# A change to a kernel

A Trainium2 kernel in raw Bass. Each change is traced through the code before it is run; then its result is given, and at the end why.

## The inputs

From the reference program:

~~~python
kernel_name = 'mk_conv_preact_d1_conv_nchw128_r4_14a504'
_drawn_inputs = setup_inputs
def setup_inputs(seed: int=0):
    np.random.seed(seed)
    _w = jnp.asarray
    def _rec_inputs():
        import jax
        import jax.numpy as jnp
        _gk = jax.random.key(seed)
        x = -0.0003957 + 1 * jax.random.normal(jax.random.fold_in(_gk, 1), (32, 32, 56, 56), jnp.float32)
        return x
    x = _rec_inputs()
    def _L0_conv_setup():
        import jax, jax.numpy as jnp
        import numpy as np
        DILATED_KS = (7, 7)
        SCALING = 1.0
        GROUPS = 1
        STRIDE = (1, 1)
        PADDING = (3, 3)
        def construct_kernel(weight, P):
            Hk, Wk = DILATED_KS
            lim_h, lim_w = (Hk // 2, Wk // 2)
            O, Cg, K = weight.shape
            ph = jnp.clip(P[0] * SCALING, -lim_h, lim_h) + lim_h
            pw = jnp.clip(P[1] * SCALING, -lim_w, lim_w) + lim_w
            ih = jnp.floor(ph).astype(jnp.int32)
            iw = jnp.floor(pw).astype(jnp.int32)
            rh = ph - ih
            rw = pw - iw
            cidx = jnp.broadcast_to(jnp.arange(Cg)[:, None], (Cg, K))
            kern = jnp.zeros((O, Cg, Hk, Wk), dtype=weight.dtype)
            corners = [(0, 0, (1 - rh) * (1 - rw)), (0, 1, (1 - rh) * rw), (1, 0, rh * (1 - rw)), (1, 1, rh * rw)]
            for di, dj, frac in corners:
                kern = kern.at[:, cidx, ih + di, iw + dj].add(weight * frac[None], mode='drop')
            return kern
        key = jax.random.key(seed)
        k1, k2, k3, k4 = jax.random.split(key, 4)
        x = jax.random.normal(k1, (32, 32, 56, 56), dtype=jnp.float32)
        weight = jax.random.normal(k2, (32, 32, 9), dtype=jnp.float32) * 0.05
        P = jax.random.normal(k3, (2, 32, 9), dtype=jnp.float32)
        bias = jax.random.normal(k4, (32,), dtype=jnp.float32) * 0.05
        return {'x': x, 'weight': weight, 'P': P, 'bias': bias}
    _L0_conv_all = _L0_conv_setup()
    _L0_conv_in = {k: v for k, v in _L0_conv_all.items() if k in ('weight', 'P', 'bias')}
    del _L0_conv_all
    return {'x': x, 'L0_conv_weight': _L0_conv_in['weight'], 'L0_conv_P': _L0_conv_in['P'], 'L0_conv_bias': _L0_conv_in['bias']}
def setup_inputs(seed=0):
    import zlib
    import numpy as np
    out = dict(_drawn_inputs(seed))
    spreads = {}
    factors = {}
    for name, (base, spread) in spreads.items():
        noise = np.random.default_rng([zlib.crc32(name.encode()), seed]).standard_normal(out[name].shape)
        drawn = base * np.exp(spread * noise) if base else spread * noise
        out[name] = jnp.asarray(drawn.astype(out[name].dtype))
    for name, factor in factors.items():
        out[name] = (out[name] * factor).astype(out[name].dtype)
    return out
~~~

## The kernel

This version passes the check below. Parts that the changes do not touch are left out, as marked.

~~~python
import concourse.bass as bass
from concourse import mybir
from contextlib import ExitStack
BATCH, CH, SIDE = 32, 32, 56
TAPS = 7
POINTS = 9
GROUPS = 4
ROWS = SIDE // GROUPS
PER = 2
UNITS = BATCH // PER
PLANE = ROWS * SIDE
PAD = TAPS // 2
WPAD = 64
QW = SIDE // 4
QS = QW + 1
N = PER * ROWS * QW
SLOTS = ROWS + 1
XLINES = PER * SLOTS
HALF = 64
X_SCALE = 256.0
W_SCALE = 2048.0
EPS = 1e-5
RING = 4
WINDOW = (2, 1, 0, 3)
STREAMS = [(1, 1), (1, 0), (1, 2), (0, 1), (0, 0), (0, 2), (2, 1), (2, 0), (2, 2)]
NS = len(STREAMS)
BATCHES = [(0, 1), (1, 2), (3, 1), (4, 2), (6, 1), (7, 2)]
THIRDS = 3
DIFFS = 4
NORMS = 2
OUTS = 7
NEWTON = 6
DMA = 16
LOAD = PER * GROUPS * DMA
SHIFTS = GROUPS * DMA
CHUNKS = 3
CP = CH * CHUNKS
def build(nc, x, weight, P, bias, out):
    fp32 = mybir.dt.float32
    fp16 = mybir.dt.float16
    i32 = mybir.dt.int32
    ALU = mybir.AluOpType
    ACT = mybir.ActivationFunctionType
    AX = mybir.AxisListType
    ctx = ExitStack()
    with ctx:
        def sb(name, shape, dt):
            return ctx.enter_context(nc.sbuf_tensor(name, shape, dt))
        def ps(name, shape):
            return ctx.enter_context(nc.psum_tensor(name, shape, fp32))
        def sem(name):
            return ctx.enter_context(nc.semaphore(name))
        xraw = sb("xraw", [128, RING * PER, PLANE], fp32)
        junk = sb("junk", [128, 2, PER, PLANE], fp16)
        moments = sb("moments", [128, 2 * PER], fp32)
        ssq = moments[:, 0:PER]
        xsum = moments[:, PER:2 * PER]
        negmean = sb("negmean", [128, PER], fp32)
        var = sb("var", [128, PER], fp32)
# ... lines 60 to 62 left out
        scale = sb("scale", [128, PER], fp32)
# ... lines 64 to 66 left out
        e = sb("e", [128, 3, 2, XLINES, QS], fp32)
        xs = sb("xs", [128, 2, NS, 2, SLOTS, QS, PER], fp16)
        xb = sb("xb", [128, 2, NS, 2, SLOTS, QS, PER], fp16)
        m11 = sb("m11", [128, N], fp32)
        eo = sb("eo", [128, N, 2], fp32)
        part = sb("part", [128, 2, N, 2], fp32)
        result = sb("result", [128, 2, PER * PLANE], fp32)
        wnat = sb("wnat", [CH, CH * POINTS], fp32)
# ... lines 75 to 83 stand in the diff
        kern = sb("kern", [128, 4, 2, 2, HALF], fp32)
# ... lines 85 to 94 stand in the diff
        ps_x = ps("ps_x", [128, 2, 512])
        ps_y = ps("ps_y", [128, 2, 512])
        ps_s = ps("ps_s", [128, 512])
        ps_stat = ps("ps_stat", [128, 512])
# ... lines 99 to 109 stand in the diff
        folded = sem("folded")
        var_ready = sem("var_ready")
        std_ready = sem("std_ready")
# ... lines 113 to 116 left out
        hi_ready = sem("hi_ready")
        lo_ready = sem("lo_ready")
        conv_done = sem("conv_done")
        m11_ready = sem("m11_ready")
        seeded = sem("seeded")
# ... lines 122 to 131 stand in the diff
        edges_zeroed = sem("edges_zeroed")
        hats = sem("hats")
        diag_ready = sem("diag_ready")
# ... lines 135 to 143 stand in the diff
        filt_summed = sem("filt_summed")
        whi_ready = sem("whi_ready")
        wlo_ready = sem("wlo_ready")
        marked = sem("marked")
        block = ctx.enter_context(nc.Block())
        def image(r, m):
            return xraw[:, r * PER + m, :]
# ... lines 151 to 169 stand in the diff
            return QS - 1 if STREAMS[s] in ((1, 1), (1, 2), (2, 1), (2, 2)) else QS
        def stream(s, par, count):
            i, j = STREAMS[s]
            if j != 1:
                return e[:, i].rearrange("p s (m n) q -> p s m (n q)", m=PER)
            src = xn[:, par, 0] if i == 1 else d[:, i // 2]
            return src[:, :, 1:2 * width(s):2].rearrange("p (m n) q -> p m n q", m=PER)
# ... lines 177 to 190 left out
        def two_phases(flat, k):
            return flat.rearrange("p (n k) -> p n k", k=4)[:, :, k::2]
        SUMS = [((1, 2), 0, 1), ((3, 4), 3, 3)]
        PURE = [(0, 4), (1, 7)]
        def filters(n):
            if n == 0:
                return sums4[:, 4:5], slice(0, 1)
# ... lines 198 to 209 stand in the diff
        def _(sp):
            def load(u, r, groups=range(GROUPS)):
                for m in range(PER):
                    for g in groups:
                        fetch(sp, u, r, m, g)
            def store(u, par):
                sp.wait_ge(combined, OUTS * u + OUTS)
                for m in range(PER):
# ... lines 218 to 223 stand in the diff
            load(2, 2)
            load(3, 3)
            with sp.Fori(0, UNITS // RING - 1) as it:
                for h in range(RING):
                    u = it * RING + h
                    sp.wait_ge(seeded, 2 * u + 2)
                    sp.wait_ge(last_group_normalised, NORMS * u + NORMS)
# ... lines 231 to 234 left out
            last_store(sp, 0)
            for par in range(2):
                sp.wait_ge(stored[par], LOAD * (UNITS // 2))
        @block.scalar
        def _(act):
            for m in range(PER):
                for g in (2, 3):
                    fetch(act, 0, 0, m, g)
# ... lines 243 to 252 stand in the diff
                act.wait_ge(negmean_ready, u + 1)
                if not isinstance(u, int) or u > 0:
                    act.wait_ge(folded, var_fold(u - 1))
                for m in range(PER):
                    last = act.activation(junk[:, r % 2, m, :], image(r, m), ACT.Square, bias=negmean[:, m:m + 1],
                                          accum_out=ssq[:, m:m + 1])
                last.then_inc(ssq_ready, 1)
            def root(u):
                act.wait_ge(var_ready, u + 1)
                act.activation(std[:, :], var[:, :], ACT.Sqrt).then_inc(std_ready, 1)
            def normalise(u, r, first=False):
                act.wait_ge(newton, NEWTON * (u + 1))
                if not first:
                    act.wait_ge(differenced, DIFFS * (u - 1))
                    act.wait_ge(hi_ready, NS * (u - 1))
                    act.wait_ge(lo_ready, NS * (u - 1))
                for m in range(PER):
                    act.activation(xn[0:96, r % 2, :, SLOTS * m + 1:SLOTS * m + 1 + ROWS, 1:1 + SIDE // 2],
                                   image(r, m)[0:96, :].rearrange("p (n w k) -> p k n w", n=ROWS, k=2),
                                   ACT.Identity, bias=offset[0:96, m:m + 1],
                                   scale=scale[0:96, m:m + 1]).then_inc(normalised, 1)
            def high(u, par, s, count, first=False):
                if s == 0:
                    act.wait_ge(normalised, NORMS * (u + 1))
                    act.wait_ge(last_group_normalised, NORMS * (u + 1))
                else:
                    act.wait_ge(differenced, DIFFS * u + {1: 1, 3: 2, 4: 3, 6: 2, 7: 4}[s])
                if not first:
                    act.wait_ge(conv_done, NS * (u - 2) + s + count)
                act.activation(halves(par, 0, s, count), stream(s, par, count), ACT.Copy).then_inc(hi_ready, count)
            def middle(u, first=False):
                act.wait_ge(conv_done, NS * u + 1)
                if not first:
                    act.wait_ge(combined, OUTS * (u - 1) + 1)
                act.activation(m11[:, :], bank(0), ACT.Identity, bias=biascol[:, 0:1],
# ... lines 288 to 346 stand in the diff
            for h in range(RING):
                u = UNITS - RING + h
                step(u, h, (u + 3) // RING, u + 1 < UNITS, u + 2 < UNITS, u + 3 < UNITS)
            last_store(act, 1)
        @block.vector
        def _(dve):
# ... lines 353 to 362 stand in the diff
                dve.reciprocal(rinv[:, :], std[:, :]).then_inc(newton, 1)
                dve.wait_ge(newton, k + 1)
                dve.tensor_tensor(rtmp[:, :], rinv[:, :], rinv[:, :], ALU.mult).then_inc(newton, 1)
                dve.wait_ge(newton, k + 2)
                dve.tensor_tensor(rtmp[:, :], rtmp[:, :], var[:, :], ALU.mult).then_inc(newton, 1)
                dve.wait_ge(newton, k + 3)
                dve.tensor_scalar(rtmp[:, :], rtmp[:, :], -0.5 * X_SCALE, 1.5 * X_SCALE,
                                  ALU.mult, ALU.add).then_inc(newton, 1)
# ... lines 371 to 374 left out
                dve.tensor_tensor(scale[:, :], rtmp[:, :], rinv[:, :], ALU.mult).then_inc(newton, 1)
                dve.wait_ge(newton, k + 5)
                dve.tensor_tensor(offset[:, :], scale[:, :], negmean[:, :], ALU.mult).then_inc(newton, 1)
            def less(o, x0, shift, x1):
                dve.tensor_tensor(o, both(x0, shift), both(x1, 0), ALU.subtract).then_inc(differenced, 1)
            def odd_differences(u, par):
                dve.wait_ge(normalised, NORMS * (u + 1))
                dve.wait_ge(last_group_normalised, NORMS * (u + 1))
                less(e[:, 1], xn[:, par, 0, :, 0:2 * QS:2], 2, xn[:, par, 0, :, 1:2 * QS:2])
            def differences(u, par):
                half = 2 * QS + 1
                dve.wait_ge(normalised, NORMS * (u + 1))
                dve.wait_ge(last_group_normalised, NORMS * (u + 1))
                even = xn[:, par, 1, :, 0:half]
                before = bass.AP(tensor=even.tensor, offset=even.offset - 1, ap=even.ap)
                less(d[:, :, :, 0:half], before, 1, xn[:, par, 0, :, 0:half])
            def second_differences(u, i):
                dve.wait_ge(differenced, DIFFS * u + 2)
                less(e[:, i], d[:, i // 2, :, 0:2 * QS:2], 2, d[:, i // 2, :, 1:2 * QS:2])
            def low(u, par, s, count):
                dve.wait_ge(hi_ready, NS * u + s + count)
                dve.tensor_tensor(halves(par, 1, s, count), stream(s, par, count), halves(par, 0, s, count),
                                  ALU.subtract).then_inc(lo_ready, count)
            def add(o, psum, x):
                dve.scalar_tensor_tensor(o, psum, scales[:, 1:2], x, ALU.mult, ALU.add).then_inc(combined, 1)
            def twice(ap):
                return ap.unsqueeze(2).broadcast_to([128, N, 2])
            def outs_0(u):
                dve.wait_ge(conv_done, NS * u + 3)
                dve.wait_ge(m11_ready, u + 1)
                add(eo[:, :, :], pair_of(ps_eo), twice(m11[:, :]))
            def outs_1(u):
                dve.wait_ge(conv_done, NS * u + 4)
                dve.wait_ge(combined, OUTS * u + 1)
                add(part[:, 0], twice(bank(3)), eo[:, :, :])
            def outs_2(u, par, nth):
                dve.wait_ge(conv_done, NS * u + 6)
                dve.wait_ge(combined, OUTS * u + 2)
                dve.wait_ge(stored[par], LOAD * nth)
                for m in range(PER):
                    add(two_phases(result[:, par, PLANE * m:PLANE * (m + 1)], 0), pair_of(ps_x)[:, m::PER],
                        part[:, 0, m::PER])
            def outs_3(u):
                dve.wait_ge(conv_done, NS * u + 7)
                dve.wait_ge(combined, OUTS * u + 1)
                add(part[:, 1], twice(bank(6)), eo[:, :, :])
            def outs_4(u, par):
                dve.wait_ge(conv_done, NS * u + 9)
                dve.wait_ge(combined, OUTS * u + 5)
                for m in range(PER):
                    add(two_phases(result[:, par, PLANE * m:PLANE * (m + 1)], 1), pair_of(ps_y)[:, m::PER],
                        part[:, 1, m::PER])
            def step(u, h, nth, nxt, stats, early):
# ... lines 428 to 454 left out
            dve.memset(zeros[:, :], 0.0).then_inc(zeros_built, 1)
# ... lines 456 to 458 left out
            dve.memset(ones[:, :], 1.0).then_inc(ones_built, 1)
            dve.memset(xn[:, :, :, :, 0:1], 0.0).then_inc(xn_zeroed, 1)
            dve.memset(xn[:, :, :, :, 1 + SIDE // 2:WPAD // 2], 0.0).then_inc(xn_zeroed, 1)
            for par in range(2):
                dve.memset(xn[:, par, :, ::SLOTS, 1:1 + SIDE // 2], 0.0).then_inc(xn_zeroed, 1)
                dve.memset(xn[96:128, par, :, ROWS::SLOTS, 1:1 + SIDE // 2], 0.0).then_inc(xn_zeroed, 1)
            dve.wait_ge(points_loaded, 2 * DMA)
# ... lines 466 to 468 left out
            for a, b, t in ((0, 16, 0), (16, 24, 1)):
                dve.scalar_tensor_tensor(hat[:, :, a:b], pts[:, t, :].unsqueeze(2).broadcast_to([CP, CHUNKS, b - a]),
                                         float(PAD), offs[:, a:b].unsqueeze(1).broadcast_to([CP, CHUNKS, b - a]),
                                         ALU.add, ALU.add).then_inc(hats, 1)
            dve.wait_ge(hats, 3)
            dve.scalar_tensor_tensor(hat[:, :, :], hat[:, :, :], -1.0, hat[:, :, :], ALU.mult, ALU.min
                                     ).then_inc(hats, 1)
            dve.wait_ge(hats, 4)
            dve.tensor_scalar(hat[:, :, :], hat[:, :, :], 1.0, 0.0, ALU.add, ALU.max).then_inc(hats, 1)
# ... lines 478 to 518 stand in the diff
                dve.wait_ge(whi_ready, n + 1)
                src, dst = filters(n)
                dve.tensor_tensor(flat(w[:, 1, dst]), flat(src), flat(w[:, 0, dst]), ALU.subtract
# ... lines 522 to 550 stand in the diff
            for h in range(4):
                u = UNITS - 4 + h
# ... lines 553 to 566 stand in the diff
            pool.memset(own[:, :], 0.0).then_inc(own_built, 1)
            for n in range(CHUNKS):
# ... lines 569 to 598 stand in the diff
                    pool.wait_ge(differenced, DIFFS * (u - 1))
                    pool.wait_ge(hi_ready, NS * (u - 1))
                    pool.wait_ge(lo_ready, NS * (u - 1))
                for m in range(PER):
                    pool.tensor_scalar(xn[96:128, u % 2, :, SLOTS * m:SLOTS * m + ROWS, 1:1 + SIDE // 2],
                                       image(u % RING, m)[96:128, :].rearrange("p (n w k) -> p k n w", n=ROWS, k=2),
                                       scale[96:128, m:m + 1], offset[96:128, m:m + 1], ALU.mult, ALU.add
                                       ).then_inc(last_group_normalised, 1)
# ... lines 607 to 638 stand in the diff
                pe.wait_ge(sum_ready, u + 1)
                pe.wait_ge(negmean_ready, u)
                fold_columns(PER, 2 * PER)
            def variance(u):
                pe.wait_ge(ssq_ready, u + 1)
                fold_columns(0, PER)
            def both_moments(u, mean_too=True):
                pe.wait_ge(ssq_ready, u + 1)
                pe.wait_ge(var_ready, u)
                if mean_too:
# ... lines 649 to 678 stand in the diff
                pe.wait_ge(lo_ready, NS * u + s + 1)
                into = bank(s).rearrange("p (n q) -> p n q", n=ROWS)
                order = [(n, q, t) for n in range(3) for q in range(2 if s < NS - 1 else 1) for t in range(2)]
                fresh = s not in (4, 5, 7, 8)
                for c, (n, q, t) in enumerate(order):
                    if n == 2 and order[c - 1][0] == 1:
                        pe.wait_ge(wlo_ready, FILTER_OF[s])
# ... lines 686 to 691 stand in the diff
                                         moving.rearrange("p n q m -> p n (q m)"),
# ... lines 693 to 699 stand in the diff
                    if s == 2 and not first:
# ... lines 701 to 709 stand in the diff
                    if s == 7:
# ... lines 711 to 717 stand in the diff
            for h in range(4):
                u = UNITS - 4 + h
                step(u, u % 2, u // 2, u + 2 < UNITS, u + 3 < UNITS)
# ... lines 721 to 734 left out
~~~

## The check

Each version is built for the chip and then run in the instruction-level simulator with its race detector on. The run must end, and the outputs must be finite and agree with the reference within bounds. A version can fail by a data race, a semaphore race, a deadlock, NaN or inf, wrong values, a read of memory that it has not written, or a refusal by the build. The simulator fills memory that was never written with NaN and refuses most reads of bytes that still belong to an earlier tile.

## Change 1, to the kernel above

~~~diff
--- before.py
+++ after.py
@@ -75,9 +75,8 @@
         pts = sb("pts", [CP, 2, CHUNKS], fp32)
         offs = sb("offs", [CP, 24], fp32)
         hat = sb("hat", [CP, CHUNKS, 24], fp32)
-        ident = sb("ident", [CH, CH], fp32)
         eye = sb("eye", [128, 128], fp32)
-        fold = sb("fold", [128, 128], fp32)
+        ident = eye[0:CH, 0:CH]
         own = sb("own", [CP, CH], fp32)
         diag = sb("diag", [CP, CHUNKS, 16, CH], fp32)
         cols = sb("cols", [CP, CHUNKS, 8, CH], fp32)
@@ -85,10 +84,11 @@
         sums4 = sb("sums4", [128, 5, 2, 2, HALF], fp32)
         w = sb("w", [128, 2, NS, 2, 2, HALF], fp16)
         wmax = sb("wmax", [CH, 1], fp32)
-        srow = sb("srow", [1, 5], fp32)
+        wmaxes = sb("wmaxes", [CH, 128], fp32)
+        power = sb("power", [128, 2], fp32)
         scales = sb("scales", [128, 3], fp32)
         biascol = sb("biascol", [128, 1], fp32)
-        ones = sb("ones", [1, 128], fp32)
+        ones = sb("ones", [CH, 128], fp32)
         unused = sb("unused", [1, 1], fp32)
         zeros = sb("zeros", [128, 512], fp16)
         ps_eo = ps("ps_eo", [128, 2, 512])
@@ -99,11 +99,13 @@
         var_ps = ps_stat[:, 0:PER]
         mean_ps = ps_stat[:, PER:2 * PER]
         x_loaded = [sem(f"x_loaded_{r}") for r in range(RING)]
+        first_image = sem("first_image")
         stored = [sem("stored_even"), sem("stored_odd")]
         weights_loaded = sem("weights_loaded")
         points_loaded = sem("points_loaded")
         bias_loaded = sem("bias_loaded")
         shifted = [[sem(f"shifted_{'even' if par == 0 else 'odd'}_{b}") for b in range(THIRDS)] for par in range(2)]
+        shifted_pure = [sem(f"shifted_pure_{b}") for b in range(THIRDS)]
         sum_ready = sem("sum_ready")
         negmean_ready = sem("negmean_ready")
         ssq_ready = sem("ssq_ready")
@@ -122,10 +124,8 @@
         combined = sem("combined")
         eye_built = sem("eye_built")
         own_built = sem("own_built")
-        fold_built = sem("fold_built")
         offs_built = sem("offs_built")
         ones_built = sem("ones_built")
-        ident_built = sem("ident_built")
         zeros_built = sem("zeros_built")
         xn_zeroed = sem("xn_zeroed")
         ends_zeroed = sem("ends_zeroed")
@@ -135,9 +135,9 @@
         cols_ready = sem("cols_ready")
         weights_turned = sem("weights_turned")
         wmax_ready = sem("wmax_ready")
-        wmax_row = sem("wmax_row")
-        srow_step = sem("srow_step")
-        scales_in_psum = sem("scales_in_psum")
+        wmax_spread = sem("wmax_spread")
+        wmax_in_psum = sem("wmax_in_psum")
+        power_step = sem("power_step")
         scales_ready = sem("scales_ready")
         kern_in_psum = sem("kern_in_psum")
         kern_ready = sem("kern_ready")
@@ -151,19 +151,22 @@
         def dram_rows(t, u, m, g):
             return t[bass.ds(u * PER + m, 1), :, GROUPS - 1 - g::GROUPS, :].rearrange("m c n w -> (m c) n w")
         def fetch(queue, u, r, m, g):
+            early = isinstance(u, int) and u == 0 and m == 0
             queue.dma_start(image(r, m)[32 * g:32 * g + 32, :].rearrange("c (n w) -> c n w", w=SIDE),
-                            dram_rows(x, u, m, g)).then_inc(x_loaded[r], DMA)
+                            dram_rows(x, u, m, g)).then_inc(first_image if early else x_loaded[r], DMA)
+        def loaded(r, nth):
+            return LOAD * nth + (LOAD // PER if r == 0 else LOAD)
         def mean_fold(u):
-            return (1, 3)[u] if isinstance(u, int) and u < 2 else u + 2
+            return (1, 3, 5)[u] if isinstance(u, int) and u < 3 else u + 3
         def var_fold(u):
-            return 2 if isinstance(u, int) and u == 0 else u + 3
+            return (2, 4)[u] if isinstance(u, int) and u < 2 else u + 4
         def put(queue, u, par, m, g):
             queue.dma_start(dram_rows(out, u, m, g),
                             result[32 * g:32 * g + 32, par, PLANE * m:PLANE * (m + 1)].rearrange(
                                 "c (n w) -> c n w", w=SIDE)).then_inc(stored[par], DMA)
         def last_store(queue, first):
-            queue.wait_ge(combined, OUTS * UNITS)
             for m in range(PER):
+                queue.wait_ge(combined, OUTS * UNITS - 1 + m)
                 for g in (first, first + 2):
                     put(queue, UNITS - 1, (UNITS - 1) % 2, m, g)
         def width(s):
@@ -198,12 +201,12 @@
             if n == 1:
                 return sums4[:, 0:2], slice(1, 3)
             if n == 2:
+                return sums4[:, 2:4], slice(3, 7, 3)
+            if n == 3:
                 return kern[:, 0::2], slice(4, 6)
-            if n == 3:
-                return sums4[:, 2:4], slice(3, 7, 3)
             return kern[:, 1::2], slice(7, 9)
         FILTER_STEPS = 5
-        FILTER_OF = (1, 2, 2, 4, 3, 3, 4, 5, 5)
+        FILTER_OF = (1, 2, 2, 3, 4, 4, 3, 5, 5)
         def flat(ap):
             return ap.rearrange("p s a b c -> p s (a b c)")
         @block.sync
@@ -218,6 +221,7 @@
                     for g in range(GROUPS):
                         put(sp, u, par, m, g)
             load(0, 0, (0, 1))
+            sp.wait_ge(first_image, LOAD // PER)
             load(1, 1)
             sp.dma_start(biascol[:, :], bias.rearrange("(a c b) -> a c b", a=1, b=1)
                          .broadcast_to([GROUPS, CH, 1])).then_inc(bias_loaded, DMA)
@@ -243,10 +247,14 @@
             act.wait_ge(ones_built, 1)
             act.activation(unused[:, :], ones[:, 0:1], ACT.Sqrt)
             def sums(u, r, nth):
-                act.wait_ge(x_loaded[r], LOAD * (nth + 1))
-                if not isinstance(u, int) or u > 0:
+                if isinstance(u, int) and u == 0:
+                    act.wait_ge(first_image, LOAD // PER)
+                else:
+                    act.wait_ge(x_loaded[r], loaded(r, nth))
                     act.wait_ge(folded, mean_fold(u - 1))
                 for m in range(PER):
+                    if m and isinstance(u, int) and u == 0:
+                        act.wait_ge(x_loaded[r], loaded(r, nth))
                     last = act.activation(junk[:, r % 2, m, :], image(r, m), ACT.Identity, accum_out=xsum[:, m:m + 1])
                 last.then_inc(sum_ready, 1)
             def squares(u, r):
@@ -288,59 +296,82 @@
                                scale=scales[:, 1:2]).then_inc(m11_ready, 1)
             def seed(u, r, k, first=False):
                 if first:
-                    act.wait_ge(marked, k + 1)
+                    act.wait_ge(marked, 1)
                 else:
                     act.wait_ge(combined, OUTS * (u - 1) + (4, 7)[k])
                 photo = xraw[:, PER * r:PER * (r + 1), :].rearrange("p m (n k) -> p m n k", k=4)[:, :, :, k::2]
                 act.activation(pair_of((ps_x, ps_y)[k]).rearrange("p (n m) k -> p m n k", m=PER), photo,
                                ACT.Copy, scale=scales[:, 2:3]).then_inc(seeded, 1)
-            def step(u, h, nth, nxt, stats, early, first=False, second=False):
+            def step(u, h, nth, nxt, stats, early):
                 a = 1 - h % 2
                 if nxt:
-                    high(u + 1, a, *BATCHES[0], first=first)
+                    high(u + 1, a, *BATCHES[0])
                 if stats:
                     squares(u + 2, (h + 2) % RING)
                 if nxt:
-                    high(u + 1, a, *BATCHES[1], first=first)
-                middle(u, first)
-                seed(u, h, 0, first)
+                    high(u + 1, a, *BATCHES[1])
+                middle(u)
+                seed(u, h, 0)
                 if early:
                     sums(u + 3, (h + 3) % RING, nth)
                 if nxt:
                     for batch in BATCHES[2:]:
-                        high(u + 1, a, *batch, first=first)
-                seed(u, h, 1, first)
+                        high(u + 1, a, *batch)
+                seed(u, h, 1)
                 if stats:
                     root(u + 2)
                     normalise(u + 2, (h + 2) % RING)
+            def take_filters(t):
+                act.wait_ge(kern_in_psum, 2 * t + 2)
+                act.wait_ge(scales_ready, 3)
+                act.activation(kern[:, :, :, t, :].rearrange("p j q (r o) -> p r (j q) o", r=2),
+                               (ps_eo, ps_x)[t][:, :, 0:256].rearrange("p r (v o) -> p r v o", o=CH),
+                               ACT.Copy, scale=scales[:, 0:1]).then_inc(kern_ready, 1)
+            def filter_high(n):
+                act.wait_ge(filt_summed, (2, 1, 3, 0, 0)[n])
+                act.wait_ge(kern_ready, 2)
+                src, dst = filters(n)
+                act.activation(flat(w[:, 0, dst]), flat(src), ACT.Copy).then_inc(whi_ready, 1)
             sums(0, 0, 0)
             squares(0, 0)
             root(0)
+            take_filters(0)
+            take_filters(1)
             act.wait_ge(xn_zeroed, 6)
             normalise(0, 0, first=True)
-            def filter_high(n):
-                act.wait_ge(filt_summed, (3, 1, 0, 2, 0)[n])
-                act.wait_ge(kern_ready, 2)
-                src, dst = filters(n)
-                act.activation(flat(w[:, 0, dst]), flat(src), ACT.Copy).then_inc(whi_ready, 1)
             act.wait_ge(edges_zeroed, 2)
             high(0, 0, *BATCHES[0], first=True)
             filter_high(0)
+            high(0, 0, *BATCHES[1], first=True)
             filter_high(1)
-            high(0, 0, *BATCHES[1], first=True)
             sums(1, 1, 0)
             filter_high(2)
+            high(0, 0, *BATCHES[2], first=True)
+            high(0, 0, *BATCHES[3], first=True)
+            act.wait_ge(bias_loaded, DMA)
+            middle(0, first=True)
             filter_high(3)
+            squares(1, 1)
+            seed(0, 0, 0, first=True)
+            high(0, 0, *BATCHES[4], first=True)
+            high(0, 0, *BATCHES[5], first=True)
             filter_high(4)
-            for batch in BATCHES[2:]:
-                high(0, 0, *batch, first=True)
-            squares(1, 1)
-            sums(2, 2, 0)
             root(1)
             normalise(1, 1, first=True)
-            act.wait_ge(bias_loaded, DMA)
-            for h in range(RING):
-                step(h, h, (h + 3) // RING, True, True, True, first=h == 0)
+            sums(2, 2, 0)
+            seed(0, 0, 1, first=True)
+            high(1, 1, *BATCHES[0], first=True)
+            high(1, 1, *BATCHES[1], first=True)
+            squares(2, 2)
+            high(1, 1, *BATCHES[2], first=True)
+            high(1, 1, *BATCHES[3], first=True)
+            sums(3, 3, 0)
+            high(1, 1, *BATCHES[4], first=True)
+            high(1, 1, *BATCHES[5], first=True)
+            root(2)
+            normalise(2, 2)
+            for h in range(1, RING):
+                step(h, h, (h + 3) // RING, True, True, True)
             with act.Fori(1, UNITS // RING - 1) as it:
                 for h in range(RING):
                     step(it * RING + h, h, it + (h + 3) // RING, True, True, True)
@@ -353,10 +384,12 @@
             def mean(u):
                 dve.wait_ge(folded, mean_fold(u))
                 dve.wait_ge(newton, NEWTON * u)
-                dve.tensor_copy(negmean[:, :], mean_ps).then_inc(negmean_ready, 1)
+                dve.tensor_scalar(negmean[:, :], mean_ps, -1.0 / (SIDE * SIDE), None, ALU.mult
+                                  ).then_inc(negmean_ready, 1)
             def spread(u):
                 dve.wait_ge(folded, var_fold(u))
-                dve.tensor_scalar(var[:, :], var_ps, -1.0, EPS, ALU.mult, ALU.add).then_inc(var_ready, 1)
+                dve.tensor_scalar(var[:, :], var_ps, 1.0 / (SIDE * SIDE), EPS, ALU.mult, ALU.add
+                                  ).then_inc(var_ready, 1)
             def rstd(u, first=False):
                 dve.wait_ge(std_ready, u + 1)
                 k = NEWTON * u
@@ -478,41 +511,37 @@
             dve.wait_ge(weights_loaded, DMA)
             dve.tensor_reduce(wmax[:, :], wnat[:, :], AX.X, ALU.max, apply_absolute_value=True
                               ).then_inc(wmax_ready, 1)
+            dve.wait_ge(wmax_ready, 1)
+            dve.tensor_scalar(wmaxes[:, :], ones[:, :], wmax[:, 0:1], None, ALU.mult).then_inc(wmax_spread, 1)
             dve.wait_ge(hats, 5)
             dve.wait_ge(own_built, 1 + CHUNKS)
             dve.wait_ge(weights_turned, 1)
             for k in range(CHUNKS):
+                if k == 2:
+                    mean(0)
                 dve.tensor_tensor(diag[:, k], hat[:, k, 0:16].unsqueeze(2).broadcast_to([CP, 16, CH]),
                                   own[:, :].unsqueeze(1).broadcast_to([CP, 16, CH]), ALU.mult
                                   ).then_inc(diag_ready, 1)
                 dve.tensor_tensor(cols[:, k], ps_s[0:CP, CH * k:CH * k + CH].unsqueeze(1).broadcast_to([CP, 8, CH]),
                                   hat[:, k, 16:24].unsqueeze(2).broadcast_to([CP, 8, CH]), ALU.mult
                                   ).then_inc(cols_ready, 1)
-            mean(0)
-            dve.wait_ge(wmax_row, 1)
-            dve.tensor_reduce(srow[:, 0:1], ps_stat[0:1, 8:8 + CH], AX.X, ALU.max).then_inc(srow_step, 1)
-            dve.wait_ge(srow_step, 1)
-            dve.tensor_scalar(srow[:, 1:2], srow[:, 0:1], 2.0 ** -60, None, ALU.max).then_inc(srow_step, 1)
-            dve.wait_ge(srow_step, 2)
-            dve.tensor_scalar(srow[:, 0:1].bitcast(i32), srow[:, 1:2].bitcast(i32), 0x7F800000, None,
-                              ALU.bitwise_and).then_inc(srow_step, 1)
-            dve.wait_ge(srow_step, 3)
-            dve.reciprocal(srow[:, 1:2], srow[:, 0:1]).then_inc(srow_step, 1)
-            dve.wait_ge(srow_step, 4)
-            dve.tensor_scalar(srow[:, 2:3], srow[:, 1:2], W_SCALE, None, ALU.mult).then_inc(srow_step, 1)
-            dve.tensor_scalar(srow[:, 3:4], srow[:, 0:1], 1.0 / (W_SCALE * X_SCALE), None,
-                              ALU.mult).then_inc(srow_step, 1)
-            dve.tensor_scalar(srow[:, 4:5], srow[:, 1:2], W_SCALE * X_SCALE, None, ALU.mult).then_inc(srow_step, 1)
-            dve.wait_ge(scales_in_psum, 1)
-            dve.tensor_copy(scales[:, :], ps_s[:, 128:131]).then_inc(scales_ready, 1)
-            dve.wait_ge(scales_ready, 1)
+            dve.wait_ge(wmax_in_psum, 1)
+            dve.tensor_reduce(power[:, 0:1], ps_y[:, 0, 0:CH], AX.X, ALU.max).then_inc(power_step, 1)
+            dve.wait_ge(power_step, 1)
+            dve.tensor_scalar(power[:, 1:2], power[:, 0:1], 2.0 ** -60, None, ALU.max).then_inc(power_step, 1)
+            dve.wait_ge(power_step, 2)
+            dve.tensor_scalar(power[:, 0:1].bitcast(i32), power[:, 1:2].bitcast(i32), 0x7F800000, None,
+                              ALU.bitwise_and).then_inc(power_step, 1)
+            dve.wait_ge(power_step, 3)
+            dve.reciprocal(power[:, 1:2], power[:, 0:1]).then_inc(power_step, 1)
+            dve.wait_ge(power_step, 4)
+            dve.tensor_scalar(scales[:, 0:1], power[:, 1:2], W_SCALE, None, ALU.mult).then_inc(scales_ready, 1)
+            dve.tensor_scalar(scales[:, 1:2], power[:, 0:1], 1.0 / (W_SCALE * X_SCALE), None,
+                              ALU.mult).then_inc(scales_ready, 1)
+            dve.tensor_scalar(scales[:, 2:3], power[:, 1:2], W_SCALE * X_SCALE, None, ALU.mult
+                              ).then_inc(scales_ready, 1)
             spread(0)
             rstd(0, first=True)
-            for t, pair in enumerate((ps_eo, ps_x)):
-                dve.wait_ge(kern_in_psum, 2 * t + 2)
-                dve.tensor_scalar(kern[:, :, :, t, :].rearrange("p j q (r o) -> p r (j q) o", r=2),
-                                  pair[:, :, 0:256].rearrange("p r (v o) -> p r v o", o=CH),
-                                  scales[:, 0:1], None, ALU.mult).then_inc(kern_ready, 1)
             def filter_sum(n, o, a, b):
                 dve.tensor_tensor(flat(o), flat(a), flat(b), ALU.add).then_inc(filt_summed, 1)
             def filter_low(n):
@@ -522,29 +551,47 @@
                                   ).then_inc(wlo_ready, 1)
             dve.wait_ge(kern_ready, 2)
             filter_sum(0, sums4[:, 0:2], kern[:, 0::2], kern[:, 1::2])
-            filter_sum(1, sums4[:, 2:4], kern[:, 0:2], kern[:, 2:4])
             dve.wait_ge(filt_summed, 1)
             filter_sum(2, sums4[:, 4:5], sums4[:, 0:1], sums4[:, 1:2])
+            filter_sum(1, sums4[:, 2:4], kern[:, 0:2], kern[:, 2:4])
             odd_differences(0, 0)
-            differences(0, 0)
             low(0, 0, *BATCHES[0])
             filter_low(0)
             low(0, 0, *BATCHES[1])
+            differences(0, 0)
+            mean(1)
+            second_differences(0, 0)
             filter_low(1)
-            second_differences(0, 0)
+            low(0, 0, *BATCHES[2])
             second_differences(0, 2)
-            mean(1)
-            for batch in BATCHES[2:4]:
-                low(0, 0, *batch)
-            for n in (2, 3, 4):
-                filter_low(n)
-            for batch in BATCHES[4:]:
-                low(0, 0, *batch)
+            low(0, 0, *BATCHES[3])
+            filter_low(2)
+            filter_low(3)
+            outs_0(0)
             spread(1)
+            low(0, 0, *BATCHES[4])
             rstd(1)
+            low(0, 0, *BATCHES[5])
+            filter_low(4)
+            outs_1(0)
+            odd_differences(1, 1)
+            low(1, 1, *BATCHES[0])
+            low(1, 1, *BATCHES[1])
             mean(2)
-            for u in range(2):
-                step(u, u, 0, True, True, True)
+            differences(1, 1)
+            outs_2(0, 0, 0)
+            second_differences(1, 0)
+            second_differences(1, 2)
+            low(1, 1, *BATCHES[2])
+            low(1, 1, *BATCHES[3])
+            outs_3(0)
+            outs_4(0, 0)
+            low(1, 1, *BATCHES[4])
+            low(1, 1, *BATCHES[5])
+            spread(2)
+            rstd(2)
+            mean(3)
+            step(1, 1, 0, True, True, True)
             with dve.Fori(1, UNITS // 2 - 2) as it:
                 for h in range(2):
                     step(it * 2 + h, h, it, True, True, True)
@@ -553,14 +600,16 @@
                 step(u, u % 2, u // 2, u + 1 < UNITS, u + 2 < UNITS, u + 3 < UNITS)
         @block.gpsimd
         def _(pool):
+            pool.dma_start(wnat[:, :], weight.rearrange("o c k -> o (c k)")).then_inc(weights_loaded, DMA)
             for t in range(2):
                 pool.dma_start(pts[:, t, :], P[t:t + 1].rearrange("t c (a k) -> (t c a) k", a=CHUNKS)
                                ).then_inc(points_loaded, DMA)
-            pool.dma_start(wnat[:, :], weight.rearrange("o c k -> o (c k)")).then_inc(weights_loaded, DMA)
-            pool.memset(ident[:, :], 0.0).then_inc(ident_built, 1)
-            pool.wait_ge(ident_built, 1)
-            pool.affine_select(out=ident[:, :], in_=ident[:, :], compare_op=ALU.not_equal, fill=1.0,
-                               base=0, pattern=[[-1, CH]], channel_multiplier=1).then_inc(ident_built, 1)
+            pool.memset(eye[:, :], 0.0).then_inc(eye_built, 1)
+            def diagonal(n, k):
+                pool.wait_ge(eye_built, n)
+                pool.affine_select(out=eye[:, :], in_=eye[:, :], compare_op=ALU.not_equal, fill=1.0,
+                                   base=32 * k, pattern=[[-1, 128]], channel_multiplier=1).then_inc(eye_built, 1)
+            diagonal(1, 0)
             for n in range(8):
                 j, q = n // 2, n % 2
                 pool.memset(offs[:, 16 + n:17 + n], -float(4 * q + j)).then_inc(offs_built, 1)
@@ -569,30 +618,26 @@
                 pool.wait_ge(own_built, n + 1)
                 pool.affine_select(out=own[:, :], in_=own[:, :], compare_op=ALU.not_equal, fill=1.0,
                                    base=-n, pattern=[[-CHUNKS, CH]], channel_multiplier=1).then_inc(own_built, 1)
-            pool.memset(eye[:, :], 0.0).then_inc(eye_built, 1)
-            for n, k in enumerate(range(1 - GROUPS, GROUPS)):
-                pool.wait_ge(eye_built, n + 1)
-                pool.affine_select(out=eye[:, :], in_=eye[:, :], compare_op=ALU.not_equal, fill=1.0,
-                                   base=32 * k, pattern=[[-1, 128]], channel_multiplier=1).then_inc(eye_built, 1)
-            pool.wait_ge(eye_built, 2 * GROUPS)
-            pool.tensor_scalar(fold[:, :], eye[:, :], -1.0 / (SIDE * SIDE), None, ALU.mult).then_inc(fold_built, 1)
+            for n, k in enumerate((-3, -2, -1, 1, 2, 3)):
+                diagonal(n + 2, k)
             for par in range(2):
                 pool.memset(xs[:, par, 0::6, :, :, QS - 1, :].rearrange("p s a n m -> p s (a n) m"), 0.0
                             ).then_inc(edges_zeroed, 1)
             for b in range(THIRDS):
-                pool.memset(xb[:, :, 3 * b + 2, 1, SLOTS - 1], 0.0).then_inc(ends_zeroed, 1)
-            def shift(u, par, b):
-                pool.wait_ge(hi_ready, NS * u + 3 * b + 3)
-                pool.wait_ge(lo_ready, NS * u + 3 * b + 3)
+                pool.memset(xb[:, :, 3 * b:3 * b + 3:2, 1, SLOTS - 1], 0.0).then_inc(ends_zeroed, 1)
+            def shift(u, par, b, first=0, count=3, landed=None):
+                pool.wait_ge(hi_ready, NS * u + 3 * b + first + count)
+                pool.wait_ge(lo_ready, NS * u + 3 * b + first + count)
                 line = QS * PER
-                run = 3 * 2 * SLOTS * line
-                src = xs[:, par, 3 * b:3 * b + 3].rearrange("p s a n q m -> p (s a n q m)")
-                dst = xb[:, par, 3 * b:3 * b + 3].rearrange("p s a n q m -> p (s a n q m)")
+                run = count * 2 * SLOTS * line
+                src = xs[:, par, 3 * b + first:3 * b + first + count].rearrange("p s a n q m -> p (s a n q m)")
+                dst = xb[:, par, 3 * b + first:3 * b + first + count].rearrange("p s a n q m -> p (s a n q m)")
                 for g in (0, 2, 1, 3):
                     past, k = divmod(WINDOW[g] + 2, GROUPS)
                     f = WINDOW.index(k)
                     pool.dma_start(dst[32 * g:32 * g + 32, 0:run - line * past],
-                                   src[32 * f:32 * f + 32, line * past:run]).then_inc(shifted[par][b], DMA)
+                                   src[32 * f:32 * f + 32, line * past:run]
+                                   ).then_inc(shifted[par][b] if landed is None else landed, DMA)
             def normalise(u):
                 pool.wait_ge(newton, NEWTON * (u + 1))
                 if u > 1:
@@ -607,32 +652,36 @@
             pool.wait_ge(ends_zeroed, THIRDS)
             pool.wait_ge(xn_zeroed, 6)
             normalise(0)
-            for u in range(UNITS):
+            for b in range(THIRDS):
+                shift(0, 0, b, 0, 1, shifted_pure[b])
+                if b == 2:
+                    normalise(1)
+                shift(0, 0, b, 1, 2)
+            for u in range(1, UNITS):
                 shift(u, u % 2, 0)
-                if u == 0:
-                    shift(u, u % 2, 1)
                 if u + 1 < UNITS:
                     normalise(u + 1)
-                if u:
-                    shift(u, u % 2, 1)
+                shift(u, u % 2, 1)
                 shift(u, u % 2, 2)
         @block.tensor
         def _(pe):
+            def mark(n):
+                return pe.matmul((ps_x, ps_y)[n // 2 % 2][:, n % 2, 0:N], zeros[:, 0:128], zeros[:, 0:N],
+                                 start=True, stop=True)
             pe.wait_ge(zeros_built, 1)
-            for n in range(8):
-                last = pe.matmul(ps_y[:, n % 2, 0:N], zeros[:, 0:128], zeros[:, 0:N], start=True, stop=True)
-            last.then_inc(marked, 1)
+            for n in range(20):
+                mark(n)
             pe.wait_ge(weights_loaded, DMA)
-            pe.wait_ge(ident_built, 2)
+            pe.wait_ge(eye_built, 2)
             by_point = wnat[:, :].rearrange("o (p k) -> o k p", k=CHUNKS)
             for k in range(CHUNKS):
-                last = pe.matmul(ps_s[0:CP, CH * k:CH * k + CH], by_point[:, k], ident[:, :], start=True, stop=True)
+                last = pe.matmul(ps_s[0:CP, CH * k:CH * k + CH], by_point[:, k], ident, start=True, stop=True)
             last.then_inc(weights_turned, 1)
-            pe.wait_ge(wmax_ready, 1)
-            pe.matmul(ps_stat[0:1, 8:8 + CH], wmax[:, :], ident[:, :], start=True, stop=True).then_inc(wmax_row, 1)
+            pe.wait_ge(wmax_spread, 1)
+            pe.matmul(ps_y[:, 0, 0:CH], wmaxes[:, :], ident, start=True, stop=True).then_inc(wmax_in_psum, 1)
             def fold_columns(a, b):
                 for p in (0, HALF):
-                    last = pe.matmul(ps_stat[p:p + HALF, a:b], fold[:, p:p + HALF], moments[:, a:b],
+                    last = pe.matmul(ps_stat[p:p + HALF, a:b], eye[:, p:p + HALF], moments[:, a:b],
                                      start=True, stop=True)
                 last.then_inc(folded, 1)
             def mean(u):
@@ -649,30 +698,25 @@
                     pe.wait_ge(sum_ready, u + 2)
                     pe.wait_ge(negmean_ready, u + 1)
                 fold_columns(0, 2 * PER if mean_too else PER)
-            pe.wait_ge(ones_built, 1)
+            pe.wait_ge(eye_built, 2 * GROUPS)
             for k in range(CHUNKS):
                 pe.wait_ge(diag_ready, k + 1)
                 pe.wait_ge(cols_ready, k + 1)
-                if k == CHUNKS - 1:
-                    pe.wait_ge(fold_built, 1)
-                    pe.wait_ge(wmax_ready, 1)
-                    mean(0)
                 for n in range(4):
                     last = pe.matmul((ps_eo, ps_x)[n // 2][:, n % 2, 0:256],
                                      diag[:, k, 4 * n:4 * n + 4, :].rearrange("p g c -> p (g c)"),
                                      cols[:, k].rearrange("p v o -> p (v o)"), start=k == 0, stop=k == CHUNKS - 1)
                     if k == CHUNKS - 1:
                         last.then_inc(kern_in_psum, 1)
-            pe.wait_ge(srow_step, 7)
-            pe.matmul(ps_s[:, 128:131], ones[:, :], srow[:, 2:5], start=True, stop=True).then_inc(scales_in_psum, 1)
+                if k == 0:
+                    mean(0)
             variance(0)
             pe.wait_ge(kern_ready, 2)
-            pe.wait_ge(scales_ready, 1)
-            for k in range(2):
-                last = pe.matmul(ps_x[:, k, 0:N], zeros[:, 0:128], zeros[:, 0:N], start=True, stop=True)
+            pe.wait_ge(scales_ready, 3)
+            pe.wait_ge(hi_ready, 1)
+            for n in range(12):
+                last = mark(n)
             last.then_inc(marked, 1)
-            mean(1)
-            both_moments(1)
             def convolve(u, par, s, nth):
                 i, j = STREAMS[s]
                 pe.wait_ge(whi_ready, FILTER_OF[s])
@@ -686,6 +730,11 @@
                     wide = min(QW, width(s) - q)
                     for p, xs_or_xb in ((HALF, xs), (0, xb)):
                         if c == 0 and p == 0 and s % 3 == 0:
+                            if isinstance(u, int) and u == 0:
+                                pe.wait_ge(shifted_pure[s // 3], SHIFTS)
+                            else:
+                                pe.wait_ge(shifted[par][s // 3], SHIFTS * (nth + 1))
+                        if c == 0 and p == 0 and s % 3 == 1 and isinstance(u, int) and u == 0:
                             pe.wait_ge(shifted[par][s // 3], SHIFTS * (nth + 1))
                         moving = xs_or_xb[:, par, s, n % 2, t:t + ROWS, q:q + wide, :]
                         last = pe.matmul(into[p:p + HALF, :, 0:PER * wide], w[:, n // 2, s, q, t, :],
@@ -693,7 +742,7 @@
                                          start=fresh and c == 0, stop=c == len(order) - 1,
                                          skip_group_check=not fresh)
                 last.then_inc(conv_done, 1)
-            def step(u, par, nth, stats, early, first=False):
+            def step(u, par, nth, stats, early, first=False, second=False):
                 for s in range(NS):
                     if s == 0 and not first:
                         pe.wait_ge(combined, OUTS * (u - 1) + 2)
@@ -701,9 +750,17 @@
                         pe.wait_ge(combined, OUTS * (u - 1) + 5)
                     if s == 3:
                         pe.wait_ge(m11_ready, u + 1)
+                    if s == 1 and first:
+                        mean(1)
+                    if s == 1 and second:
+                        both_moments(2)
+                    if s == 4 and first:
+                        variance(1)
+                    if s == 7 and first:
+                        mean(2)
+                    if s == 4 and stats and not first:
+                        both_moments(u + 2, early)
                     if s == 4:
-                        if stats:
-                            both_moments(u + 2, early)
                         pe.wait_ge(seeded, 2 * u + 1)
                     if s == 6:
                         pe.wait_ge(combined, OUTS * u + 1)
@@ -711,7 +768,7 @@
                         pe.wait_ge(seeded, 2 * u + 2)
                     convolve(u, par, s, nth)
             for u in range(2):
-                step(u, u, 0, True, True, first=u == 0)
+                step(u, u, 0, True, True, first=u == 0, second=u == 1)
             with pe.Fori(1, UNITS // 2 - 2) as it:
                 for h in range(2):
                     step(it * 2 + h, h, it, True, True)
~~~

### Trace

1. Hunks in order.
- Allocations: `ident` becomes the view `eye[0:CH, 0:CH]`; `fold` and `srow` go; `wmaxes` and `power` come in; `ones` grows to 32 partitions.
- Semaphores: `first_image`, `shifted_pure`, `wmax_spread`, `wmax_in_psum`, `power_step` come in; `ident_built`, `fold_built` and the `srow` ones go.
- `fetch`, `loaded`, `mean_fold`, `var_fold`, `last_store` are recounted.
- Filters 2 and 3 swap places, in `filters`, `FILTER_OF` and `filter_high`.
- SP waits for `first_image`; ACT splits `sums(0)` and takes the kern evacuation.
- ACT, DVE and PE prologues for units 0 and 1 are interleaved anew.
- `mean`/`spread` carry the 1/(56*56) factor; scales are formed on 128 partitions from `ps_y`.
- Pool builds one `eye` by seven diagonals, the last six later; shifts of unit 0 are split.
- PE marks `ps_x`/`ps_y` 20 + 12 times and reads `eye` for transposes and folds.

2. Load counts. LOAD = 2*4*16 = 128. Image 0 of unit 0 sends four DMAs to `first_image`: 64 = LOAD // PER. Image 1 sends 64 to `x_loaded[0]`, so `loaded(0, 0)` = 64. Unit 4 gives 192 = 64 + 128, the last unit of that slot (12, nth 3) gives 448 = 64 + 384. Other slots use 128*(nth+1). Closed by these sums; each wait asks for the full total of everything issued so far.

3. Fold counts. PE issues mean(0) 1, variance(0) 2, mean(1) 3 at s=1, variance(1) 4 at s=4, mean(2) 5 at s=7. Step 1 issues `both_moments(2)` at s=1, giving 6, and `both_moments(3)` at s=4, giving 7. `mean_fold` gives 1, 3, 5, then 6 for u=3 and 7 for u=4. `var_fold` gives 2, 4, then 6 and 7. They agree, the middle trip too: unit u adds one fold each step.

4. Sign and factor. `eye` holds ones instead of -1/3136. `mean` multiplies by -1/3136, so `negmean` is still minus the mean. `spread` now multiplies the sum of squares by +1/3136 and adds EPS, formerly the minus cancelled the minus. Same values.

5. Scales. `wmaxes[c, p] = wmax[c]` for all 128 p. The matmul with `ident` gives out[p, c] = wmax[c], and the max over 32 columns lands on each partition. `power_step` runs 1 to 4 ahead of each dependent read. The three scales raise `scales_ready` to 3, which PE and ACT await. The bank is `ps_y[:, 0]`; PE writes it again only after `scales_ready` 3, and the reduce precedes that. No bank is touched by two engines at once here.

6. Kern evacuation on ACT: `take_filters(0)` waits for `kern_in_psum` 2 and `scales_ready` 3, `take_filters(1)` for 4. PE marks `ps_x` only after `kern_ready` 2. ScalarE may read PSUM and write SBUF fp32. Legal and ordered.

7. Can the new prologue lock? ACT `middle(0)` needs `conv_done` 1; that needs filter 1 hi/lo, `shifted_pure[0]` = 64 and `shifted[0][0]` = 64 (awaited only at s=1). The pure shift needs hi/lo of stream 0, both issued before. DVE `mean(1)` needs fold 3, which PE issues after stream 0; DVE has done `filter_low(0)` before it. `spread(1)` needs fold 4, after stream 3, which needs filters up to 3: `filter_low(2)` is DVE's third low and precedes. Pool's `normalise(1)` needs newton 12, from `rstd(1)`, fed by ACT `root(1)`, which needs only hi work and filter sums already issued. No cycle appears.

8. Filter swap. `filters(2)` is now `sums4[:, 2:4]` into streams 3 and 6, `filters(3)` is `kern[:, 0::2]` into 4 and 5. `FILTER_OF` has 3 at positions 3 and 6, 4 at 4 and 5. The `filt_summed` order is sums 0, 4:5, 2:4, so `(2, 1, 3, 0, 0)` matches.

9. The shared identity. Who writes `eye[0:32, 0:32]` and when? Pool: `pool.memset(eye[:, :], 0.0)` gives `eye_built` 1, `diagonal(1, 0)` gives 2. Then after the `offs` and `own` work:
`for n, k in enumerate((-3, -2, -1, 1, 2, 3)): diagonal(n + 2, k)`.
Each is `pool.affine_select(out=eye[:, :], in_=eye[:, :], ... base=32 * k, pattern=[[-1, 128]])`, so its output is all 128 by 128 elements, rows 0-31 and columns 0-31 among them. They raise `eye_built` to 3 through 8.

10. Who reads them? PE: `pe.wait_ge(eye_built, 2)`, then three matmuls with `ident` as moving operand into `ps_s`, then, after `wmax_spread` 1, a fourth into `ps_y[:, 0, 0:CH]`. `pe.wait_ge(eye_built, 2 * GROUPS)` (8) comes only after all four. So the reads are ordered behind the first diagonal, but not behind the six rewrites.

11. Does something hold the pool back instead? Between `diagonal(1, 0)` and the last `diagonal(7, 3)` the pool waits only on `own_built` and `eye_built`, both its own. Pool waits for neither `weights_turned` nor `wmax_in_psum`. `weights_loaded` orders the DMA before PE but does not delay pool's selects. `wmax_spread` comes from DVE, whose chain starts with points, `hats` and `weights_loaded`; printed lines give it no wait for `eye_built` 8. DVE waits for `own_built` 4 only after the spread, and that is before the six selects anyway.

12. Do the rewritten values save it? For k other than 0 the block 0-31 by 0-31 meets no cell with p - c + 32k = 0, so each rewrite stores the same values. That makes a wrong result unlikely, but the write and the read of the same bytes remain unordered. Before the change `ident` was its own tensor, finished at `ident_built` 2, so no later write touched it. The Trainium skill's overview page states that engines run in parallel and synchronise only through semaphores, and calls unsynced access to one memory a hazard.

13. Other places. `last_store` waits 7*16 - 1 + m, and `outs_4` issues one add per image, so image 0 is complete at 111. `ends_zeroed` now covers streams 3b and 3b+2, the ends that the split shift leaves unwritten, still 3 increments. `ones` is read by DVE long after its memset, behind the `wmax_ready` wait.

14. Weighing: counts, values and progress hold in steps 2-8 and 13. Steps 9-12 leave PE's reads of `eye[0:32, 0:32]` with no order against six pool writes, on every schedule in the happens-before sense. The forecast is a data race on `eye` in the prologue, before any output is formed.

Verdict before the run: it fails with a data race (chance of passing: 6 in 100).

### Result

The version was refused by the build.

~~~text
AssertionError: activation partition size mismatch: AP[0] has 1 partitions, AP[1] has 32 partitions
  line 789, in kernel: build(nc, *args)
  line 242, in build: @block.scalar
  line 248, in _: act.activation(unused[:, :], ones[:, 0:1], ACT.Sqrt)
~~~

## Trying a fix

The build refuses the ACT warm-up `act.activation(unused[:, :], ones[:, 0:1], ACT.Sqrt)`. AP[0] with 1 partition is `unused`, shaped [1, 1]. AP[1] with 32 is `ones[:, 0:1]`, since the change turned `ones` from [1, 128] into [CH, 128] for `wmaxes` and left this reader as it was. The warm-up needs one element, so its input can be cut to `ones[0:1, 0:1]`. The other printed reader, the `wmaxes` multiply, has 32 partitions on each operand. The refusal came before any run, so it says nothing of steps 9 to 12. The order they found missing is supplied too: PE's first wait on `eye_built` goes from 2 to `2 * GROUPS`, the memset plus seven diagonals, before it reads `ident`.

~~~diff
--- before.py
+++ after.py
@@ -246,5 +246,5 @@
                     fetch(act, 0, 0, m, g)
             act.wait_ge(ones_built, 1)
-            act.activation(unused[:, :], ones[:, 0:1], ACT.Sqrt)
+            act.activation(unused[:, :], ones[0:1, 0:1], ACT.Sqrt)
             def sums(u, r, nth):
                 if isinstance(u, int) and u == 0:
@@ -673,5 +673,5 @@
                 mark(n)
             pe.wait_ge(weights_loaded, DMA)
-            pe.wait_ge(eye_built, 2)
+            pe.wait_ge(eye_built, 2 * GROUPS)
             by_point = wnat[:, :].rearrange("o (p k) -> o k p", k=CHUNKS)
             for k in range(CHUNKS):
~~~

Both activation operands then have one partition. All eight `eye_built` increments precede PE's four reads of `ident`, so no Pool write of `eye` remains after them. Pool reaches count 8 on its own `own_built` and `eye_built` waits, so the stronger wait closes no cycle. No count or space total moves. The remaining risk is a second fault in the rearranged prologue that the refusal hid, perhaps at left-out lines; the printed counts speak for passing. Chance of passing: 82 in 100.

The patched version passed the check.

The run confirms the two edits together; neither ran alone, nor did the patched version on a chip. `ones[0:1, 0:1]` cures the refusal and gives up nothing. The wait for `2 * GROUPS` adds the order that steps 9 to 12 found missing, but gives up the overlap of PE's transposes with the last six selects. A separate `ident` tensor, as before the change, would keep that overlap.

## Why change 1 failed

An activation's input and output have to cover equally many partitions, and the builder compares them as it adds the instruction. The rule comes from the message; the shapes come from the code. Before the change `ones` had one partition, so its full slice matched `unused`.

The second rule is that a write to bytes that another engine reads needs a semaphore order against that read. Before the change `ident` was its own tensor and had no write after `ident_built` 2.

On a chip. The build refuses this version, so no program exists and nothing reaches a chip.

The trace in hindsight. Step 1 noted that "`ones` grows to 32 partitions". Step 13 then closed it with "`ones` is read by DVE long after its memset". That asks only about time and only about the new reader; the old reader on ACT was visited by no step, although its line is printed as context in the diff, next to the altered `sums`, and `unused` is printed with its shape. Step 7 also says that ACT `root(1)` needs only hi work and filter sums already issued; the code gives it `act.wait_ge(var_ready, u + 1)`, so it also needs `spread(1)` and with it fold 4. The same step lists `shifted[0][0]` among the needs of `conv_done` 1; stream 0 of unit 0 awaits only `shifted_pure[0]`, and `shifted[0][0]` is first awaited by stream 1. Step 6 says that PE marks `ps_x` only after `kern_ready` 2; that holds for the last twelve marks alone, since the first twenty also reach `ps_x`, ahead of the kern matmuls and so without harm to them.

The overlap of steps 9 to 12 does stand in the printed code. Whether the detector would report it was not shown, since the build ended first and the patched version orders the reads as well. Step 14 ranked it first, although a refusal by the build comes before any run.

To carry over. When a change alters a buffer's partition dimension, look up every remaining use that slices it with `[:, ...]`, unchanged context lines included. For an activation, compare the partition counts of input and output.
